# A change to a kernel

A Trainium2 kernel in raw Bass. Each change is traced through the code before it is run; then its result is given, and at the end why.

## The inputs

The reference program's inputs, by name, type and shape:

~~~text
x: float32 [32, 32, 512]
ctx_1024: float32 [32, 257, 512]
L0_xattn_Wq: float32 [512, 512]
L0_xattn_bq: float32 [512]
L0_xattn_Wk: float32 [512, 512]
L0_xattn_bk: float32 [512]
L0_xattn_Wv: float32 [512, 512]
L0_xattn_bv: float32 [512]
L0_xattn_Wo: float32 [512, 512]
L0_xattn_bo: float32 [512]
L0_xattn_raw_thresholds: float32 [16, 1, 1]
L0_attn_Wq: float32 [2, 8, 512, 64]
L0_attn_Wk: float32 [2, 8, 512, 64]
L0_attn_Wv: float32 [2, 8, 512, 64]
L0_attn_Wg: float32 [2, 512, 512]
L0_attn_Wo: float32 [2, 512, 512]
L0_attn_gn_scale: float32 [2, 512]
L0_attn_gn_bias: float32 [2, 512]
L0_attn_ln1_scale: float32 [2, 512]
L0_attn_ln1_bias: float32 [2, 512]
L0_attn_ln2_scale: float32 [2, 512]
L0_attn_ln2_bias: float32 [2, 512]
L0_attn_ffn_w1: float32 [2, 512, 2048]
L0_attn_ffn_w2: float32 [2, 2048, 512]
L0_ffn_router_w: float32 [8, 512]
L0_ffn_w_gate: float32 [8, 1024, 512]
L0_ffn_w_up: float32 [8, 1024, 512]
L0_ffn_w_down: float32 [8, 512, 1024]
~~~

## The kernel

This version passes the check below. Parts that the changes do not touch are left out, as marked.

~~~python
from contextlib import ExitStack
import numpy as np
import concourse.bass as bass
from concourse import mybir
F32 = mybir.dt.float32
F32R = mybir.dt.float32r
I32 = mybir.dt.int32
U32 = mybir.dt.uint32
ALU = mybir.AluOpType
ACT = mybir.ActivationFunctionType
AX = mybir.AxisListType
P = 128
D = 512
DC = D // P
NB, S = 32, 32
TOK = NB * S
NT = TOK // P
BPT = P // S
SK = 257
SKE = SK + 1
XH = 16
XD = D // XH
HPC = P // XD
# ... lines 24 to 31 left out
WS = 4
# ... lines 33 to 39 left out
PARTS = [(0, 0), (0, 1), (1, 0)]
VEC = {"bq": 0, "bk": 4, "bv": 8, "thr": 12, "head": 16}
NVEC = 20
def r(ap):
    return ap.bitcast(F32)
# ... lines 45 to 48 left out
def products(nc, out, terms, lhs, rhs, start=True):
    steps = [(t, a, b) for t in terms for a, b in PARTS]
    for n, (t, a, b) in enumerate(steps):
        last = nc.tensor.matmul(out, lhs(t, a), rhs(t, b), start=start and n == 0, stop=n == len(steps) - 1)
    return last
def build(nc, a, out, dbg=None):
    with ExitStack() as whole:
        def holder(stack):
            def sb(name, shape, dt=F32):
                return stack.enter_context(nc.sbuf_tensor(name, shape, dt))
            return sb
        taken = []
        def sem(name):
            taken.append(nc.alloc_semaphore(name))
            return taken[-1]
# ... lines 64 to 68 left out
        bank = [whole.enter_context(nc.psum_tensor(f"bank{i}", [P, 512], F32)) for i in range(8)]
        X = keep("X", [P, NT, D])
        ident = keep("ident", [P, P])
        vec = keep("vec", [P, NVEC])
# ... lines 73 to 75 left out
        cross_attention(nc, a, whole, holder, sem, bank, X, ident, vec, mhalf, x1_stats, xg)
        end_phase()
        A = keep("A", [P, NT, D])
        if dbg != "x1":
            yg = nc.dram_tensor("yg", (SLOTS, D), F32).ap()
            retention_layers(nc, a, whole, holder, sem, bank, X, A, ident, vec, mhalf, x1_stats)
            end_phase()
            if dbg is None or dbg == "x3":
                mixture(nc, a, out, whole, holder, sem, bank, X, A, ident, mhalf, xg, yg)
                return
            done = sem("dbg_done")
# ... lines 87 to 92 left out
        if dbg == "x1":
            done = sem("dbg_done")
# ... lines 95 to 100 left out
def cross_attention(nc, a, whole, holder, sem, bank, X, ident, vec, mhalf, x1_stats, xg):
    def col(name, c=0):
        return vec[:, VEC[name] + c:VEC[name] + c + 1]
    with ExitStack() as phase:
        sb = holder(phase)
        wk = sb("wk", [P, 2, DC, D], F32R)
# ... lines 107 to 116 stand in the diff
        ctx_hi, ctx_lo, zeroed = sem("ctx_hi"), sem("ctx_lo"), sem("zeroed")
        with ExitStack() as inner:
            sbi = holder(inner)
# ... lines 120 to 127 stand in the diff
            rstd = sbi("rstd", [P, NT])
            xh = sbi("xh", [P, 2, D])
            th = sbi("th", [P, 5, DC])
            x_in = [sem(f"x_in{i}") for i in range(2)]
            vec_in, id_in, cl_in, misc_in = sem("vec_in"), sem("id_in"), sem("cl_in"), sem("misc_in")
# ... lines 133 to 141 stand in the diff
                @block.sync
                def _(sp):
                    xv = a["x"].rearrange("(t p) d -> p t d", p=P)
                    sp.dma_start(X[:, 0:4, :], xv[:, 0:4, :]).then_inc(x_in[0], 16)
                    sp.dma_start(ident[:, :], a["ident"]).then_inc(id_in, 16)
                    sp.dma_start(X[:, 4:8, :], xv[:, 4:8, :]).then_inc(x_in[1], 16)
                    sp.dma_start(raw[0][:, :, :], weights[0][0]).then_inc(w_in[0], 16)
                    sp.dma_start(vec[:, :], a["vec"]).then_inc(vec_in, 16)
                    sp.dma_start(craw[:, :, :], a["ctx_last"]).then_inc(cl_in, 16)
                    for i in (1, 2):
# ... lines 152 to 162 stand in the diff
                    pool.wait_ge(half_set, 1)
                    for i in range(2):
                        pool.wait_ge(veps_ok, i + 1)
                        nc.gpsimd.tensor_tensor(rstd[:, 4 * i:4 * i + 4], veps[:, 4 * i:4 * i + 4], mhalf[:, 0:4], ALU.pow).then_inc(rstd_ok, 1)
                    nc.gpsimd.memset(r(ctx[0][:, :, :, SK:SKE]), 0.0).then_inc(zeroed, 1)
                    pool.wait_ge(ctx_hi, 1)
                    nc.gpsimd.tensor_tensor(ctx[0][:, 1, :, 0:SK], ctxraw[0][:, :, :], r(ctx[0][:, 0, :, 0:SK]), ALU.subtract).then_inc(ctx_lo, 1)
                @block.vector
                def _(dve):
                    for i in range(2):
# ... lines 173 to 180 left out
                        nc.vector.tensor_scalar(veps[:, 4 * i:4 * i + 4], mv[:, 4 * i:4 * i + 4, 1], 1e-5, None, ALU.add).then_inc(veps_ok, 1)
                    def normalise(t):
# ... lines 183 to 185 left out
                        nc.vector.tensor_scalar(xh[:, t % 2, :], X[:, t, :], mv[:, t, 0:1], rstd[:, t:t + 1],
                                                ALU.subtract, ALU.mult).then_inc(xh_ok, 1)
                    def turned_lo(t):
                        dve.wait_ge(xT_hi, t + 1)
                        nc.vector.tensor_tensor(xT[:, 1, :, t * P:(t + 1) * P], bank[t % 2][:, :].rearrange("p (c n) -> p c n", c=DC),
                                                r(xT[:, 0, :, t * P:(t + 1) * P]), ALU.subtract).then_inc(xT_lo, 1)
                    def weight_lo(i):
                        dve.wait_ge(w_hi, i + 1)
                        nc.vector.tensor_tensor(weights[i][1][:, 1, :, :], raw[i % 3][:, :, :], r(weights[i][1][:, 0, :, :]), ALU.subtract).then_inc(w_lo, 1)
                    def query_lo(n):
                        half, dc = n // 4, n % 4
                        dve.wait_ge(q_hi, n + 1)
                        hi = qT[:, 0, dc, half * 512:(half + 1) * 512]
                        nc.vector.scalar_tensor_tensor(qT[:, 1, dc, half * 512:(half + 1) * 512], bank[2 + n % 2][:, :], col("bq", dc),
                                                       r(hi), ALU.add, ALU.subtract).then_inc(q_lo, 1)
                    normalise(0)
                    normalise(1)
                    turned_lo(0)
                    normalise(2)
                    turned_lo(1)
                    normalise(3)
                    weight_lo(0)
                    turned_lo(2)
                    turned_lo(3)
                    dve.wait_ge(vec_in, 16)
                    for n in range(4):
                        normalise(4 + n)
                        query_lo(n)
# ... lines 214 to 228 stand in the diff
                    nc.vector.tensor_scalar(th[:, 1, :], raw_thr, 0.0, None, ALU.max).then_inc(th_dve, 1)
                    dve.wait_ge(th_act, 2)
                    dve.wait_ge(th_dve, 2)
                    nc.vector.tensor_tensor(th[:, 4, :], th[:, 1, :], th[:, 3, :], ALU.add).then_inc(th_dve, 1)
                    dve.wait_ge(th_dve, 3)
                    nc.vector.tensor_scalar(thr[:, :], th[:, 4, :], float(np.sqrt(np.float32(XD))), None, ALU.mult).then_inc(th_dve, 1)
                @block.scalar
                def _(act):
                    def weight_hi(i):
                        act.wait_ge(w_in[i], 16)
                        nc.scalar.activation(weights[i][1][:, 0, :, :], raw[i % 3][:, :, :], ACT.Copy).then_inc(w_hi, 1)
                    def turned_hi(t):
                        act.wait_ge(x_turned, t + 1)
                        nc.scalar.activation(xT[:, 0, :, t * P:(t + 1) * P], bank[t % 2][:, :].rearrange("p (c n) -> p c n", c=DC),
                                             ACT.Copy).then_inc(xT_hi, 1)
                    def query_hi(n):
                        half, dc = n // 4, n % 4
                        act.wait_ge(q_ps, n + 1)
                        nc.scalar.activation(qT[:, 0, dc, half * 512:(half + 1) * 512], bank[2 + n % 2][:, :], ACT.Identity,
                                             bias=col("bq", dc)).then_inc(q_hi, 1)
                    turned_hi(0)
                    turned_hi(1)
                    weight_hi(0)
                    turned_hi(2)
                    turned_hi(3)
                    act.wait_ge(vec_in, 16)
# ... lines 255 to 263 stand in the diff
                    query_hi(5)
                    act.wait_ge(ctx_in[0], 16)
                    nc.scalar.activation(ctx[0][:, 0, :, 0:SK], ctxraw[0][:, :, :], ACT.Copy).then_inc(ctx_hi, 1)
                    query_hi(6)
# ... lines 268 to 274 stand in the diff
                    nc.scalar.activation(th[:, 3, :], th[:, 2, :], ACT.Ln, bias=1.0).then_inc(th_act, 1)
                @block.tensor
                def _(pe):
                    pe.wait_ge(id_in, 16)
                    def turn(t):
# ... lines 280 to 283 left out
                        for c in range(DC):
                            last = nc.tensor.transpose(bank[t % 2][:, c * P:(c + 1) * P], xh[:, t % 2, c * P:(c + 1) * P], ident[:, :])
                        last.then_inc(x_turned, 1)
                    def query(n):
                        half, dc = n // 4, n % 4
                        if n >= 2:
                            pe.wait_ge(q_lo, n - 1)
                        products(nc, bank[2 + n % 2][:, :], range(DC), lambda c, h: wq[:, h, c, dc * P:(dc + 1) * P],
# ... lines 292 to 294 left out
                    pe.wait_ge(w_lo, 1)
                    pe.wait_ge(xT_lo, 4)
                    for n in range(4):
                        query(n)
                        turn(4 + n)
# ... lines 300 to 314 stand in the diff
            pr = sbi("pr", [P, DC, SKE])
            umax = sbi("umax", [P, DC])
            keepany = sbi("keepany", [P, DC])
            sc = sbi("sc", [P, DC])
            nb = sbi("nb", [P, DC])
# ... lines 320 to 337 stand in the diff
                @block.sync
                def _(sp):
                    def load(it, k):
                        b = BPT * it + k
                        sp.dma_start(ctxraw[k % 2][:, :, :], ctx_view[bass.ds(b, 1), :, :].rearrange("o p (c n) -> p (o c) n", c=DC)).then_inc(ctx_in[k % 2], 16)
                    ZT = SLOTS // P // NT
                    xg_tiles = xg.rearrange("(n p) d -> p n d", p=P)
                    for k in range(1, BPT):
# ... lines 346 to 350 left out
                    with sp.Fori(1, NT) as it:
                        for k in range(BPT):
                            sp.wait_ge(ctx_hi, BPT * it + k - 1)
                            sp.wait_ge(ctx_lo, BPT * it + k - 1)
                            load(it, k)
                        sp.dma_start(xg_tiles[:, bass.ds(ZT * (it - 1), ZT), :], zero[:, :].unsqueeze(1).broadcast_to([P, ZT, D])).then_inc(filled, 16)
                    rest = ZT * (NT - 1)
                    sp.dma_start(xg_tiles[:, rest:, :], zero[:, :].unsqueeze(1).broadcast_to([P, SLOTS // P - rest, D])).then_inc(filled, 16)
                    sp.wait_ge(filled, 16 * NT)
                @block.gpsimd
                def _(pool):
                    nc.gpsimd.memset(r(ctx[1][:, :, :, SK:SKE]), 0.0).then_inc(zeroed, 1)
                    nc.gpsimd.memset(zero[:, :], 0.0).then_inc(zeroed, 1)
                    def context_lo(it, k, b):
                        pool.wait_ge(ctx_hi, b + 1)
                        nc.gpsimd.tensor_tensor(ctx[k % 2][:, 1, :, 0:SK], ctxraw[k % 2][:, :, :], r(ctx[k % 2][:, 0, :, 0:SK]),
                                                ALU.subtract).then_inc(ctx_lo, 1)
                    def spread_q(b):
                        src = r(qT[:, :, :, :]).rearrange("p h c n -> p (h c) n")[:, :, bass.ds(b * S, S)]
                        nc.gpsimd.tensor_tensor(qbd[:, :, :, :].rearrange("p h c (g n) -> p (h c) g n", g=HPC),
                                                src.unsqueeze(2).broadcast_to([P, 2 * DC, HPC, S]),
                                                vec[:, VEC["head"]:VEC["head"] + HPC].unsqueeze(1).unsqueeze(3).broadcast_to([P, 2 * DC, HPC, S]),
                                                ALU.mult).then_inc(qbd_ok, 1)
                    def normalise(b):
                        pool.wait_ge(rsum_ok, b + 1)
# ... lines 376 to 383 stand in the diff
                            if not (first and k == 0):
                                pool.wait_ge(s_ps, DC * b)
                            spread_q(b)
                            if not (last and k == BPT - 1):
# ... lines 388 to 393 left out
                    def add_bias(t):
                        pool.wait_ge(x1_sum, t + 1)
                        xt = X[:, bass.ds(t, 1), :].rearrange("p o d -> p (o d)")
                        nc.gpsimd.tensor_tensor(xt, xt, bo_bc[:, :], ALU.add).then_inc(x1_ok, 1)
# ... lines 398 to 403 left out
                def _(act):
                    def context_hi(k, use, b):
                        act.wait_ge(ctx_in[k % 2], 16 * use)
                        nc.scalar.activation(ctx[k % 2][:, 0, :, 0:SK], ctxraw[k % 2][:, :, :], ACT.Copy).then_inc(ctx_hi, 1)
                    def exps(b):
                        act.wait_ge(soft_ok, 5 * b + 5)
                        for c in range(DC):
# ... lines 411 to 422 stand in the diff
                            b = BPT * it + k
                            begin = first and k == 0
                            if begin:
                                act.wait_ge(zeroed, 3)
                            for dc in range(DC):
                                act.wait_ge(k_ps, DC * b + dc + 1)
                                nc.scalar.activation(kT[:, 0, dc, :], bank[K_BANK[dc]][:, 0:SKE], ACT.Identity, bias=col("bk", dc)).then_inc(k_hi, 1)
                                if dc == 1 and k == 1 and not first:
                                    heads_hi(it - 1)
# ... lines 432 to 442 stand in the diff
                        body(it, False, False)
                    body(NT - 1, False, True)
                    turned(NB - 1)
                    heads_hi(NT - 1)
                @block.vector
                def _(dve):
                    def weigh(b):
                        for c in range(DC):
                            dve.wait_ge(ex_ok, DC * b + c + 1)
                            nc.vector.scalar_tensor_tensor(pr[:, c, 0:SK], u[:, c, 0:SK], floor[:, c:c + 1], ex[:, c, 0:SK],
                                                           ALU.is_gt, ALU.mult, accum_out=psums[:, c:c + 1]).then_inc(pr_ok, 1)
# ... lines 454 to 467 stand in the diff
                            nc.vector.tensor_scalar(u[:, c, 0:SK], bank[2 + c % 2][:, 0:SK], thr[:, c:c + 1], None,
# ... lines 469 to 480 stand in the diff
                        nc.vector.tensor_scalar(keepany[:, :], umax[:, :], 0.0, None, ALU.is_gt).then_inc(soft_ok, 1)
                        nc.vector.tensor_scalar(floor[:, :], umax[:, :], 0.0, NEG_HUGE, ALU.is_le, ALU.mult).then_inc(soft_ok, 1)
                        dve.wait_ge(soft_ok, n + 2)
                        nc.vector.tensor_scalar(sc[:, :], keepany[:, :], INV_SQRT_XD, None, ALU.mult).then_inc(soft_ok, 1)
                        dve.wait_ge(soft_ok, n + 3)
                        nc.vector.tensor_tensor(nb[:, :], sc[:, :], umax[:, :], ALU.mult).then_inc(soft_ok, 1)
                        dve.wait_ge(soft_ok, n + 4)
                        nc.vector.tensor_scalar(nb[:, :], nb[:, :], -1.0, None, ALU.mult).then_inc(soft_ok, 1)
                    def project_lo(t):
                        dve.wait_ge(oT_hi, t + 1)
                        nc.vector.tensor_tensor(oT_hl[:, 1, :, :], oT[:, :, :], r(oT_hl[:, 0, :, :]), ALU.subtract).then_inc(oT_lo, 1)
                    def add_x(t):
                        dve.wait_ge(o_ps, t + 1)
                        xt = X[:, bass.ds(t, 1), :].rearrange("p o d -> p (o d)")
                        nc.vector.tensor_tensor(xt, bank[7][:, :], xt, ALU.add).then_inc(x1_sum, 1)
                    def statistics(t):
                        dve.wait_ge(x1_ok, t + 1)
                        nc.vector.bn_stats(x1_stats[:, bass.ds(t, 1), :].rearrange("p o s -> p (o s)"),
                                           X[:, bass.ds(t, 1), :].rearrange("p o d -> p (o d)")).then_inc(x1_measured, 1)
                    def body(it, first):
                        for k in range(BPT):
                            b = BPT * it + k
                            begin = first and k == 0
                            if k == BPT - 1 and not first:
                                statistics(it - 1)
                            for dc in range(DC):
                                dve.wait_ge(k_hi, DC * b + dc + 1)
                                nc.vector.scalar_tensor_tensor(kT[:, 1, dc, :], bank[K_BANK[dc]][:, 0:SKE], col("bk", dc), r(kT[:, 0, dc, :]),
# ... lines 509 to 535 stand in the diff
                @block.tensor
                def _(pe):
                    def turn(b):
                        pe.wait_ge(pn_ok, b + 1)
                        for kt in range(2):
                            for c in range(DC):
# ... lines 542 to 559 stand in the diff
                            pe.wait_ge(k_lo, DC * b + c + 1)
                            if not (begin and c < 2):
                                pe.wait_ge(u_ok, DC * b + c - 1)
                            if c == 0:
                                pe.wait_ge(qbd_ok, b + 1)
                            products(nc, bank[2 + c % 2][:, 0:SKE], range(1), lambda _, h: qbd[:, h, c, :],
                                     lambda _, h: kT[:, h, c, :]).then_inc(s_ps, 1)
                    def project(t):
                        pe.wait_ge(oT_lo, t + 1)
                        products(nc, bank[7][:, :], range(DC), lambda c, h: oT_hl[:, h, c, :], lambda c, h: wo[:, h, c, :]).then_inc(o_ps, 1)
                    def body(it, first):
                        for k in range(BPT):
                            b = BPT * it + k
                            begin = first and k == 0
# ... lines 574 to 580 stand in the diff
                                pe.wait_ge(k_lo, DC * b + 1 + kt)
                                products(nc, bank[kt][:, :], range(DC), lambda c, h: ctx[k % 2][:, h, c, kt * P:(kt + 1) * P],
                                         lambda c, h: wv[:, h, c, :]).then_inc(v_ps, 1)
                            value(0)
                            if k == 1 and not first:
                                project(it - 1)
                            if not begin:
                                pe.wait_ge(k_lo, DC * b + DC)
# ... lines 589 to 592 left out
                            if not begin:
                                if not (first and k == 1):
                                    pe.wait_ge(oT_ok, HPC * (b - 1))
# ... lines 596 to 599 left out
                    turn(NB - 1)
                    pe.wait_ge(oT_ok, HPC * (NB - 1))
                    attend(BPT - 1, NB - 1, None)
                    project(NT - 1)
def retention_layers(nc, a, whole, holder, sem, bank, X, A, ident, vec, mhalf, x1_stats):
    with ExitStack() as phase:
        sb = holder(phase)
# ... lines 607 to 621 left out
        wv, wg, wo = (sba(n, [P, 2, DC, D], F32R) for n in ("r_wv", "r_wg", "r_wo"))
# ... lines 623 to 654 left out
        m = {n: sem("r_" + n) for n in names}
        w_in = [sem(f"r_w_in{i}") for i in range(WS)]
        f_in = [sem(f"r_f_in{i}") for i in range(FS)]
# ... lines 658 to 669 left out
        with nc.Block() as block:
            @block.sync
            def _(sp):
                sp.dma_start(rot[:, :, :], a["rot"]).then_inc(m["tab_in"], 16)
                sp.dma_start(decay[:, :, :, :], a["decay"]).then_inc(m["tab_in"], 16)
                with sp.Fori(0, L) as layer:
                    sp.wait_ge(m["f_hi"], 2 * FC * layer + FS)
                    sp.wait_ge(m["f_lo"], 2 * FC * layer + FS)
                    sp.dma_start(gn_bc[:, :, :], a["gn"][bass.ds(layer, 1), :, :, :].rearrange("o p k d -> p (o k) d")).then_inc(m["gn_in"], 16)
                    sp.dma_start(lnv[:, :, :, :], a["lnv"][bass.ds(layer, 1), :, :].rearrange("o p n -> p (o n)")).then_inc(m["gn_in"], 16)
                    for j in range(10):
                        if j >= WS:
                            sp.wait_ge(m["w_hi"], 10 * layer + j - WS + 1)
                            sp.wait_ge(m["w_lo"], 10 * layer + j - WS + 1)
                        sp.dma_start(wraw[j % WS][:, :, :], a["wa"][bass.ds(layer, 1), j, :, :].rearrange("o p (c n) -> p (o c) n", c=DC)).then_inc(w_in[j % WS], 16)
                    wait_alone(sp, m["w_hi"], 10 * layer + 10)
                    sp.wait_ge(m["w_lo"], 10 * layer + 10)
                    with sp.Fori(0, 2) as half:
                        with sp.Fori(0, FC // FS) as it:
                            for k in range(FS):
# ... lines 690 to 692 left out
                                sp.dma_start(fraw[k][:, :], a["wf"][bass.ds(layer, 1), bass.ds(FS * it + k, 1), :, :].rearrange("o q p n -> p (o q n)")).then_inc(f_in[k], 16)
            @block.gpsimd
            def _(pool):
# ... lines 696 to 703 left out
                with pool.Fori(0, L) as layer:
                    n0 = 8 * layer
                    def combine(n, j):
                        pool.wait_ge(m["rc_ok"], 4 * n + 2 * j + 2)
                        c4, s4, o4 = (split_halves(z[:, j, :]) for z in (rc, rs, qk))
                        nc.gpsimd.tensor_tensor(o4[:, :, 0, :], c4[:, :, 0, :], s4[:, :, 1, :], ALU.subtract).then_inc(m["qk_ok"], 1)
                        nc.gpsimd.tensor_tensor(o4[:, :, 1, :], c4[:, :, 1, :], s4[:, :, 0, :], ALU.add).then_inc(m["qk_ok"], 1)
                    pool.wait_ge(m["gn_in"], 32 * layer + 32)
                    def body(it, first, last):
                        for k in range(2):
# ... lines 714 to 724 left out
                            for j in range(2):
                                nc.gpsimd.tensor_tensor(sws[:, j, :], sw[:, :], gn_bc[:, j, :], ALU.mult).then_inc(m["sws_ok"], 1)
                            if end:
                                root(veps[:, 0:EARLY], rstd[:, 0:EARLY], EARLY, m["ve2_ok"], 2 * layer + 1, m["rs2_ok"])
                            for j in range(2):
                                pool.wait_ge(m["p_hi"], 2 * n + j + 1)
                                nc.gpsimd.tensor_tensor(p_hl[:, 1, j, :, :], pf[:, j, :, :], r(p_hl[:, 0, j, :, :]), ALU.subtract).then_inc(m["p_lo"], 1)
# ... lines 732 to 736 left out
            def _(act):
# ... lines 738 to 740 left out
                with act.Fori(0, L) as layer:
                    n0 = 8 * layer
                    def weights_hi(j):
                        if j == 4:
                            act.wait_ge(m["down_ps"], 2 * FC * layer + FS)
                        act.wait_ge(w_in[j % WS], 16 * len(range(j % WS, 10, WS)) * layer + 16 * (j // WS) + 16)
                        nc.scalar.activation(matrices[j // 2][:, 0, :, j % 2 * 256:(j % 2 + 1) * 256], wraw[j % WS][:, :, :], ACT.Copy).then_inc(m["w_hi"], 1)
# ... lines 748 to 836 left out
            def _(dve):
# ... lines 838 to 865 left out
                with dve.Fori(0, L) as layer:
                    n0 = 8 * layer
                    def weights_lo(j):
                        dve.wait_ge(m["w_hi"], 10 * layer + j + 1)
                        w, cols = matrices[j // 2], slice(j % 2 * 256, (j % 2 + 1) * 256)
                        nc.vector.tensor_tensor(w[:, 1, :, cols], wraw[j % WS][:, :, :], r(w[:, 0, :, cols]), ALU.subtract).then_inc(m["w_lo"], 1)
# ... lines 872 to 902 left out
                    def turned_lo(dst, bk, hi, rows=slice(0, P)):
                        return nc.vector.tensor_tensor(dst, bk[rows, :].rearrange("p (c n) -> p c n", c=DC), r(hi), ALU.subtract)
# ... lines 905 to 943 left out
                            nc.vector.tensor_tensor(vv[:, 1, :], bank[2][:, :], r(vv[:, 0, :]), ALU.subtract).then_inc(m["v_lo"], 1)
# ... lines 945 to 972 left out
                    def norm2_lo(t):
                        dve.wait_ge(m["x2_hi"], n0 + t + 1)
                        cols = slice(t * P, (t + 1) * P)
# ... lines 976 to 1157 left out
def mixture(nc, a, out, whole, holder, sem, bank, X, A, ident, mhalf, xg, yg):
    with ExitStack() as phase:
        sb = holder(phase)
# ... lines 1161 to 1163 left out
        with ExitStack() as inner:
            sbi = holder(inner)
            tab = sbi("tab", [P, 2 * P + NE + NE * NE + NG])
            upper, ones = tab[:, 0:P], tab[:, P:2 * P]
# ... lines 1168 to 1199 left out
            with nc.Block() as block:
# ... lines 1201 to 1220 left out
                def _(dve):
                    tiles = (range(0, NT // 2), range(NT // 2, NT))
                    def add(i):
# ... lines 1224 to 1317 left out
        with ExitStack() as inner:
# ... lines 1319 to 1321 left out
            raw = [sbi(f"e_raw{i}", [P, DC, 512]) for i in range(3)]
# ... lines 1323 to 1329 left out
            w_in = [sem(f"e_w_in{i}") for i in range(3)]
# ... lines 1331 to 1344 left out
            with nc.Block() as block:
# ... lines 1346 to 1387 left out
                def _(act):
# ... lines 1389 to 1413 left out
                    def store(g, n, first):
# ... lines 1415 to 1420 left out
                        act.dma_start(y_v[bass.ds(g, 1), :, :, :].rearrange("o p t d -> p (o t) d"), yb[:, :, :]).then_inc(m["y_out"], 16)
# ... lines 1422 to 1452 left out
                def _(dve):
                    def split_lo(g, pos):
                        dve.wait_ge(m["w_hi"], count(g, pos))
                        nc.vector.tensor_tensor(w[pos % 3][:, 1, :, :], raw[pos % 3][:, :, :], r(w[pos % 3][:, 0, :, :]), ALU.subtract).then_inc(m["w_lo"], 1)
                    def hidden(g, j):
# ... lines 1458 to 1460 left out
                        for t in range(2):
                            dve.wait_ge(m["si_ok"], 4 * g + 2 * j + t + 1)
                            nc.vector.tensor_tensor(hid[:, t, :], bank[2 + t][:, :], si[:, t, :], ALU.mult).then_inc(m["hid_ok"], 1)
                    def hidden_lo(g, j):
                        for t in range(2):
                            dve.wait_ge(m["h_hi"], 4 * g + 2 * j + t + 1)
                            nc.vector.tensor_tensor(hT[j][:, 1, 2 * t:2 * t + 2, :], hid[:, t, :].rearrange("p (c n) -> p c n", n=GT),
                                                    r(hT[j][:, 0, 2 * t:2 * t + 2, :]), ALU.subtract).then_inc(m["h_lo"], 1)
                    def x_lo(g):
                        for t in range(2):
                            dve.wait_ge(m["x_hi"], 2 * g + t + 1)
                            nc.vector.tensor_tensor(xT[:, 1, :, t * P:(t + 1) * P], bank[6 + t][:, :].rearrange("p (c n) -> p c n", c=DC),
                                                    r(xT[:, 0, :, t * P:(t + 1) * P]), ALU.subtract).then_inc(m["x_lo"], 1)
# ... lines 1474 to 1499 left out
                def _(pe):
                    def wide(g, pos, banks):
                        pe.wait_ge(m["w_lo"], count(g, pos))
# ... lines 1503 to 1506 left out
                    def down(n, pos, j):
                        pe.wait_ge(m["w_lo"], n)
# ... lines 1509 to 1546 left out
        with ExitStack() as inner:
            sbi = holder(inner)
            rows = sbi("rows", [P, NT, 2, D])
            got = [sem(f"c_got{t}") for t in range(NT)]
            part, summed, stored = sem("c_part"), sem("c_summed"), sem("c_stored")
            with nc.Block() as block:
                @block.gpsimd
                def _(pool):
                    for t in range(NT):
                        for k in range(2):
                            nc.gpsimd.indirect_dma_start(out=rows[:, t, k, :], out_offset=None, in_=yg[:, :],
                                                         in_offset=bass.IndirectOffsetOnAxis(ap=slot[:, k, t:t + 1], axis=0)).then_inc(got[t], 16)
                @block.vector
                def _(dve):
                    for t in range(NT):
                        dve.wait_ge(got[t], 32)
                        nc.vector.scalar_tensor_tensor(X[:, t, :], rows[:, t, 0, :], gate[:, 0, t:t + 1], X[:, t, :], ALU.mult, ALU.add).then_inc(part, 1)
                        dve.wait_ge(part, t + 1)
                        nc.vector.scalar_tensor_tensor(X[:, t, :], rows[:, t, 1, :], gate[:, 1, t:t + 1], X[:, t, :], ALU.mult, ALU.add).then_inc(summed, 1)
# ... lines 1566 to 1572 left out
def chunked(w):
    return np.ascontiguousarray(np.asarray(w).reshape(-1, P, w.shape[-1]).transpose(1, 0, 2))
def by_partition(v):
    return np.asarray(v).reshape(-1, P).T
def position_tables():
    f = np.float32
    base = (np.arange(0, E, 2, dtype=f) + f(0.4 * E)) / f(1.4 * E)
    pos = np.arange(S, dtype=f)
    scale = base[None, :] ** (pos[:, None] / f(256))
    angle = pos[:, None] * (f(1.0) / f(10000.0) ** (np.arange(E // 2, dtype=f) / f(E // 2)))[None, :]
    sin, cos = np.sin(angle), np.cos(angle)
    rot = np.stack([cos * scale, sin * scale, cos * (f(1) / scale), sin * (f(1) / scale)], axis=1)
    gammas = f(1.0) - f(2.0) ** (f(-5.0) - np.arange(H, dtype=f))
    tok = np.arange(P)
    diff = (tok[None, :] % S - tok[:, None] % S).astype(f)
    same = (tok[None, :] // S == tok[:, None] // S) & (diff >= 0)
    d = np.where(same[None], gammas[:, None, None] ** np.maximum(diff, 0)[None], f(0))
    decay = d.reshape(2, DC, P, P).transpose(2, 0, 1, 3)
    return np.tile(rot, (BPT, 1, 1)).astype(f), decay.astype(f)
def arrays_of(inputs):
    g = {k: np.asarray(v) for k, v in inputs.items()}
    out = {"x": g["x"].reshape(TOK, D)}
# ... lines 1595 to 1604 stand in the diff
    vecs = [by_partition(g["L0_xattn_" + k]) for k in ("bq", "bk", "bv")]
    vecs.append(np.repeat(thr.reshape(DC, HPC), XD, axis=1).T)
    vecs.append(np.repeat(np.eye(HPC, dtype=np.float32), XD, axis=0))
# ... lines 1608 to 1614 stand in the diff
    wa = np.concatenate([wq, wk, wv, g["L0_attn_Wg"], g["L0_attn_Wo"]], axis=2)
    out["wa"] = wa.reshape(L, DC, P, 10, 256).transpose(0, 3, 2, 1, 4).reshape(L, 10, P, DC * 256)
    w1 = g["L0_attn_ffn_w1"].reshape(L, DC, P, FC, P).transpose(0, 3, 2, 1, 4).reshape(L, FC, P, D)
    w2 = g["L0_attn_ffn_w2"].reshape(L, FC, P, D)
    out["wf"] = np.concatenate([w1, w2], axis=3)
    out["gn"] = np.broadcast_to(np.stack([g["L0_attn_gn_scale"], g["L0_attn_gn_bias"]], 1)[:, None], (L, P, 2, D))
# ... lines 1621 to 1623 left out
    for j in range(2):
        for w in (gt, up):
            pieces.append(w[:, 512 * j:512 * (j + 1), :].transpose(0, 2, 1).reshape(NE, DC, P, 512).transpose(0, 2, 1, 3))
    for j in range(2):
        pieces.append(down[:, :, 512 * j:512 * (j + 1)].transpose(0, 2, 1).reshape(NE, DC, P, D).transpose(0, 2, 1, 3))
    out["we"] = np.stack(pieces, axis=1).reshape(NE, PIECES, P, DC * 512)
    lnv = np.stack([g["L0_attn_" + k].reshape(L, DC, P) for k in ("ln1_scale", "ln1_bias", "ln2_scale", "ln2_bias")], axis=1)
    out["lnv"] = lnv.transpose(0, 3, 1, 2).reshape(L, P, 4 * DC)
    out["rw"] = chunked(g["L0_ffn_router_w"].T)
    col = lambda v: np.broadcast_to(v.astype(np.float32).reshape(-1), (P, v.size))
    i, e = np.arange(P), np.arange(NE)
# ... lines 1635 to 1648 left out
~~~

## The check

Each version is built for the chip and then run in the instruction-level simulator with its race detector on. The run must end, and the outputs must be finite and agree with the reference within bounds. A version can fail by a data race, a semaphore race, a deadlock, NaN or inf, wrong values, a read of memory that it has not written, or a refusal by the build. The simulator fills memory that was never written with NaN and refuses most reads of bytes that still belong to an earlier tile.

## Change 1, to the kernel above

~~~diff
--- before.py
+++ after.py
@@ -107,10 +107,11 @@
         wv = sb("wv", [P, 2, DC, D], F32R)
         wo = sb("wo", [P, 2, DC, D], F32R)
         qT = sb("qT", [P, 2, DC, TOK], F32R)
-        vlast = sb("vlast", [3 * NB, D], F32R)
+        vlast = sb("vlast", [P, DC, NB])
         thr = sb("thr", [P, DC])
         bo_bc = sb("bo_bc", [P, D])
-        eye32 = sb("eye32", [P, NB, 32])
+        own_q = sb("own_q", [P, S])
+        same_head = sb("same_head", [P, P])
         ctxraw = [sb("ctxraw0", [P, DC, SK])]
         ctx = [sb("ctx0", [P, 2, DC, SKE], F32R)]
         ctx_in = [sem("ctx_in0"), sem("ctx_in1")]
@@ -120,8 +121,7 @@
             xT = sbi("xT", [P, 2, DC, TOK], F32R)
             raw = [sbi(f"raw{i}", [P, DC, D]) for i in range(3)]
             wq = sbi("wq", [P, 2, DC, D], F32R)
-            craw = sbi("craw", [P, DC, P])
-            cl = sbi("cl", [P, 2, DC, P], F32R)
+            craw = sbi("craw", [P, DC, NB])
             stats = sbi("stats", [P, NT, 6])
             mv = sbi("mv", [P, NT, 2])
             veps = sbi("veps", [P, NT])
@@ -133,9 +133,9 @@
             w_in = [sem(f"w_in{i}") for i in range(4)]
             half_set, x_stats, x_aggr, veps_ok, rstd_ok = sem("half_set"), sem("x_stats"), sem("x_aggr"), sem("veps_ok"), sem("rstd_ok")
             xh_ok, x_turned, xT_hi, xT_lo = sem("xh_ok"), sem("x_turned"), sem("xT_hi"), sem("xT_lo")
-            w_hi, w_lo, cl_hi, cl_lo = sem("w_hi"), sem("w_lo"), sem("cl_hi"), sem("cl_lo")
+            w_hi, w_lo = sem("w_hi"), sem("w_lo")
             q_ps, q_hi, q_lo = sem("q_ps"), sem("q_hi"), sem("q_lo")
-            vl_ps, vl_hi, vl_lo = sem("vl_ps"), sem("vl_hi"), sem("vl_lo")
+            vl_ps, vl_ok = sem("vl_ps"), sem("vl_ok")
             th_act, th_dve = sem("th_act"), sem("th_dve")
             weights = [(a["xwq"], wq), (a["xwv"], wv), (a["xwk"], wk), (a["xwo"], wo)]
             with nc.Block() as block:
@@ -152,11 +152,12 @@
                         sp.dma_start(raw[i][:, :, :], weights[i][0]).then_inc(w_in[i], 16)
                     sp.dma_start(ctxraw[0][:, :, :], a["ctx"][0].rearrange("p (c n) -> p c n", c=DC)).then_inc(ctx_in[0], 16)
                     sp.dma_start(bo_bc[:, :], a["bo_bc"]).then_inc(misc_in, 16)
-                    sp.dma_start(eye32[:, :, :], a["eye32"]).then_inc(misc_in, 16)
+                    sp.dma_start(own_q[:, :], a["own_q"]).then_inc(misc_in, 16)
+                    sp.dma_start(same_head[:, :], a["same_head"]).then_inc(misc_in, 16)
                     sp.wait_ge(w_hi, 1)
                     sp.wait_ge(w_lo, 1)
                     sp.dma_start(raw[0][:, :, :], weights[3][0]).then_inc(w_in[3], 16)
-                    sp.wait_ge(misc_in, 32)
+                    sp.wait_ge(misc_in, 48)
                 @block.gpsimd
                 def _(pool):
                     nc.gpsimd.memset(mhalf[:, :], -0.5).then_inc(half_set, 1)
@@ -214,15 +215,11 @@
                         turned_lo(4 + n)
                     weight_lo(1)
                     query_lo(4)
-                    dve.wait_ge(cl_hi, 1)
-                    nc.vector.tensor_tensor(cl[:, 1, :, :], craw[:, :, :], r(cl[:, 0, :, :]), ALU.subtract).then_inc(cl_lo, 1)
                     query_lo(5)
                     weight_lo(2)
                     query_lo(6)
                     query_lo(7)
                     weight_lo(3)
-                    dve.wait_ge(vl_hi, 1)
-                    nc.vector.tensor_tensor(vlast[2 * NB:, :], bank[4][2 * NB:3 * NB, :], r(vlast[2 * NB:, :]), ALU.subtract).then_inc(vl_lo, 1)
                     dve.wait_ge(vec_in, 16)
                     raw_thr = vec[:, VEC["thr"]:VEC["thr"] + DC]
                     nc.vector.scalar_tensor_tensor(th[:, 0, :], raw_thr, -1.0, raw_thr, ALU.mult, ALU.max).then_inc(th_dve, 1)
@@ -255,9 +252,6 @@
                     for n in range(4):
                         query_hi(n)
                         turned_hi(4 + n)
-                        if n == 2:
-                            act.wait_ge(cl_in, 16)
-                            nc.scalar.activation(cl[:, 0, :, :], craw[:, :, :], ACT.Copy).then_inc(cl_hi, 1)
                     weight_hi(1)
                     query_hi(4)
                     weight_hi(2)
@@ -268,7 +262,7 @@
                     query_hi(7)
                     weight_hi(3)
                     act.wait_ge(vl_ps, 1)
-                    nc.scalar.activation(vlast[:, :], bank[4][0:3 * NB, :], ACT.Copy).then_inc(vl_hi, 1)
+                    nc.scalar.activation(vlast[:, :, :], bank[4][:, 0:DC * NB].rearrange("p (c n) -> p c n", c=DC), ACT.Copy).then_inc(vl_ok, 1)
                     act.wait_ge(th_dve, 1)
                     nc.scalar.activation(th[:, 2, :], th[:, 0, :], ACT.Exp, scale=-1.0).then_inc(th_act, 1)
                     act.wait_ge(th_act, 1)
@@ -300,15 +294,19 @@
                     pe.wait_ge(xT_lo, NT)
                     for n in range(4, 8):
                         query(n)
-                    pe.wait_ge(w_lo, 2)
-                    pe.wait_ge(cl_lo, 1)
-                    products(nc, bank[4][:, :], range(DC), lambda c, h: cl[:, h, c, :], lambda c, h: wv[:, h, c, :]).then_inc(vl_ps, 1)
+                    pe.wait_ge(w_in[1], 16)
+                    pe.wait_ge(cl_in, 16)
+                    for dc in range(DC):
+                        for c in range(DC):
+                            last = nc.tensor.matmul(bank[4][:, dc * NB:(dc + 1) * NB], raw[1][:, c, dc * P:(dc + 1) * P], craw[:, c, :],
+                                                    start=c == 0, stop=c == DC - 1)
+                    last.then_inc(vl_ps, 1)
         with ExitStack() as inner:
             sbi = holder(inner)
             ctxraw.append(sbi("ctxraw1", [P, DC, SK]))
             ctx.append(sbi("ctx1", [P, 2, DC, SKE], F32R))
             kT = sbi("kT", [P, 2, DC, SKE], F32R)
-            v = [sbi(f"v{i}", [P, 2, 2, D], F32R) for i in range(2)]
+            v = [sbi(f"v{i}", [P, 2, D]) for i in range(2)]
             qbd = sbi("qbd", [P, 2, DC, P], F32R)
             u = sbi("u", [P, DC, SKE])
             ex = sbi("ex", [P, DC, SKE])
@@ -320,18 +318,18 @@
             floor = sbi("floor", [P, DC])
             psums = sbi("psums", [P, DC])
             rsum = sbi("rsum", [P, DC])
-            plast = sbi("plast", [P, DC, 3, NB])
-            pT = sbi("pT", [P, 2, 2, DC, P], F32R)
-            pTl = sbi("pTl", [3 * NB, DC, P], F32R)
+            plast = sbi("plast", [P, DC, S])
+            pT = sbi("pT", [P, 2, DC, P])
+            olast = sbi("olast", [P, DC, S])
             oT = sbi("oT", [P, DC, P])
             zero = sbi("zero", [P, D])
             oT_hl = sbi("oT_hl", [P, 2, DC, P], F32R)
             k_ps, v_ps, s_ps, p_turned, pv_ps, o_ps = (sem(n) for n in ("k_ps", "v_ps", "s_ps", "p_turned", "pv_ps", "o_ps"))
-            k_hi, k_lo, v_hi, v_lo = (sem(n) for n in ("k_hi", "k_lo", "v_hi", "v_lo"))
+            k_hi, k_lo, v_ok = (sem(n) for n in ("k_hi", "k_lo", "v_ok"))
             u_ok, soft_ok, ex_ok, pr_ok, rsum_ok, pn_ok, plast_ok = (
                 sem(n) for n in ("u_ok", "soft_ok", "ex_ok", "pr_ok", "rsum_ok", "pn_ok", "plast_ok"))
-            pT_hi, pT_lo, oT_ok, oT_hi, oT_lo, x1_sum, x1_ok = (
-                sem(n) for n in ("pT_hi", "pT_lo", "oT_ok", "oT_hi", "oT_lo", "x1_sum", "x1_ok"))
+            pT_ok, spread_ps, olast_ok, oT_ok, oT_biased, oT_hi, oT_lo, x1_sum, x1_ok = (
+                sem(n) for n in ("pT_ok", "spread_ps", "olast_ok", "oT_ok", "oT_biased", "oT_hi", "oT_lo", "x1_sum", "x1_ok"))
             qbd_ok, filled, x1_measured = sem("qbd_ok"), sem("filled"), sem("x1_measured")
             ctx_view = a["ctx"]
             with nc.Block() as block:
@@ -376,8 +374,8 @@
                         nc.gpsimd.tensor_tensor(pr[:, :, 0:SK], pr[:, :, 0:SK], rsum[:, :].unsqueeze(2).broadcast_to([P, DC, SK]),
                                                 ALU.mult).then_inc(pn_ok, 1)
                         pool.wait_ge(pn_ok, b + 1)
-                        nc.gpsimd.tensor_tensor(plast[:, :, :, :], pr[:, :, SK - 1:SK].unsqueeze(3).broadcast_to([P, DC, 3, NB]),
-                                                eye32[:, bass.ds(b, 1), :].unsqueeze(1).broadcast_to([P, DC, 3, NB]), ALU.mult).then_inc(plast_ok, 1)
+                        nc.gpsimd.tensor_tensor(plast[:, :, :], pr[:, :, SK - 1:SK].broadcast_to([P, DC, S]),
+                                                own_q[:, :].unsqueeze(1).broadcast_to([P, DC, S]), ALU.mult).then_inc(plast_ok, 1)
                     def body(it, first, last):
                         for k in range(BPT):
                             b = BPT * it + k
@@ -411,12 +409,10 @@
                             nc.scalar.activation(ex[:, c, 0:SK], u[:, c, 0:SK], ACT.Exp, bias=nb[:, c:c + 1], scale=sc[:, c:c + 1]).then_inc(ex_ok, 1)
                     def turned(b):
                         for kt in range(2):
-                            act.wait_ge(p_turned, 3 * b + kt + 1)
-                            nc.scalar.activation(pT[:, 0, kt, :, :], bank[4 + kt][:, :].rearrange("p (c n) -> p c n", c=DC), ACT.Copy).then_inc(pT_hi, 1)
-                        act.wait_ge(p_turned, 3 * b + 3)
-                        nc.scalar.activation(pTl[:, :, :], bank[6][0:3 * NB, :].rearrange("p (c n) -> p c n", c=DC), ACT.Copy).then_inc(pT_hi, 1)
+                            act.wait_ge(p_turned, 2 * b + kt + 1)
+                            nc.scalar.activation(pT[:, kt, :, :], bank[4 + kt][:, :].rearrange("p (c n) -> p c n", c=DC), ACT.Copy).then_inc(pT_ok, 1)
                     def heads_hi(t):
-                        act.wait_ge(oT_ok, HPC * BPT * (t + 1))
+                        act.wait_ge(oT_biased, t + 1)
                         nc.scalar.activation(oT_hl[:, 0, :, :], oT[:, :, :], ACT.Copy).then_inc(oT_hi, 1)
                     def body(it, first, last):
                         for k in range(BPT):
@@ -432,11 +428,11 @@
                                 if dc == 1 and not (last and k == BPT - 1):
                                     context_hi(k + 1, 2 * it + (k + 1) // 2 + 1, b + 1)
                             act.wait_ge(v_ps, 2 * b + 1)
-                            nc.scalar.activation(v[k % 2][:, 0, 0, :], bank[0][:, :], ACT.Copy).then_inc(v_hi, 1)
+                            nc.scalar.activation(v[k % 2][:, 0, :], bank[0][:, :], ACT.Copy).then_inc(v_ok, 1)
                             if not begin:
                                 turned(b - 1)
                             act.wait_ge(v_ps, 2 * b + 2)
-                            nc.scalar.activation(v[k % 2][:, 0, 1, :], bank[1][:, :], ACT.Copy).then_inc(v_hi, 1)
+                            nc.scalar.activation(v[k % 2][:, 1, :], bank[1][:, :], ACT.Copy).then_inc(v_ok, 1)
                             exps(b)
                     body(0, True, False)
                     with act.Fori(1, NT - 1) as it:
@@ -454,14 +450,10 @@
                     def reciprocal(b):
                         dve.wait_ge(pr_ok, DC * (b + 1))
                         nc.vector.reciprocal(rsum[:, :], psums[:, :]).then_inc(rsum_ok, 1)
-                    def turned_lo(b):
-                        for kt in range(2):
-                            dve.wait_ge(pT_hi, 3 * b + kt + 1)
-                            nc.vector.tensor_tensor(pT[:, 1, kt, :, :], bank[4 + kt][:, :].rearrange("p (c n) -> p c n", c=DC),
-                                                    r(pT[:, 0, kt, :, :]), ALU.subtract).then_inc(pT_lo, 1)
-                        dve.wait_ge(pT_hi, 3 * b + 3)
-                        nc.vector.tensor_tensor(pTl[NB:2 * NB, :, :], bank[6][NB:2 * NB, :].rearrange("p (c n) -> p c n", c=DC),
-                                                r(pTl[NB:2 * NB, :, :]), ALU.subtract).then_inc(pT_lo, 1)
+                    def last_token(b):
+                        dve.wait_ge(spread_ps, b + 1)
+                        nc.vector.tensor_tensor(olast[:, :, :], bank[6][:, 0:P].rearrange("p (c n) -> p c n", c=DC),
+                                                vlast[:, :, bass.ds(b, 1)].broadcast_to([P, DC, S]), ALU.mult).then_inc(olast_ok, 1)
                     def threshold(b, cs):
                         for c in cs:
                             dve.wait_ge(s_ps, DC * b + c + 1)
@@ -469,12 +461,16 @@
                                                     ALU.subtract, ALU.max, accum_out=umax[:, c:c + 1]).then_inc(u_ok, 1)
                     def heads(k, b):
                         dve.wait_ge(pv_ps, b + 1)
+                        dve.wait_ge(olast_ok, b + 1)
                         for g in range(HPC):
                             rows = slice(g * XD, (g + 1) * XD)
                             nc.vector.tensor_tensor(oT[rows, :, k * S:(k + 1) * S],
                                                     bank[7][rows, :].rearrange("p (c n) -> p c n", c=DC)[:, :, g * S:(g + 1) * S],
-                                                    vec[rows, VEC["bv"]:VEC["bv"] + DC].unsqueeze(2).broadcast_to([XD, DC, S]),
-                                                    ALU.add).then_inc(oT_ok, 1)
+                                                    olast[rows, :, :], ALU.add).then_inc(oT_ok, 1)
+                    def bias_heads(t):
+                        dve.wait_ge(oT_ok, HPC * BPT * (t + 1))
+                        nc.vector.tensor_tensor(oT[:, :, :], oT[:, :, :], vec[:, VEC["bv"]:VEC["bv"] + DC].unsqueeze(2).broadcast_to([P, DC, P]),
+                                                ALU.add).then_inc(oT_biased, 1)
                     def softmax_terms(b):
                         n = 5 * b
                         dve.wait_ge(u_ok, DC * b + DC)
@@ -509,27 +505,25 @@
                                                                ALU.add, ALU.subtract).then_inc(k_lo, 1)
                                 if dc == 1 and k == 1 and not first:
                                     project_lo(it - 1)
-                            def value_lo(kt):
-                                dve.wait_ge(v_hi, 2 * b + kt + 1)
-                                nc.vector.tensor_tensor(v[k % 2][:, 1, kt, :], bank[kt][:, :], r(v[k % 2][:, 0, kt, :]), ALU.subtract).then_inc(v_lo, 1)
-                            value_lo(0)
                             if k == 1 and not first:
                                 add_x(it - 1)
                             threshold(b, (0, 1))
                             if not begin:
-                                turned_lo(b - 1)
-                            value_lo(1)
+                                last_token(b - 1)
                             threshold(b, (2, 3))
                             softmax_terms(b)
                             weigh(b)
                             reciprocal(b)
                             if not begin:
                                 heads((k - 1) % BPT, b - 1)
+                            if k == 0 and not first:
+                                bias_heads(it - 1)
                     body(0, True)
                     with dve.Fori(1, NT) as it:
                         body(it, False)
-                    turned_lo(NB - 1)
+                    last_token(NB - 1)
                     heads(BPT - 1, NB - 1)
+                    bias_heads(NT - 1)
                     project_lo(NT - 1)
                     add_x(NT - 1)
                     statistics(NT - 1)
@@ -542,18 +536,17 @@
                                 last = nc.tensor.transpose(bank[4 + kt][:, c * P:(c + 1) * P], pr[:, c, kt * P:(kt + 1) * P], ident[:, :])
                             last.then_inc(p_turned, 1)
                         pe.wait_ge(plast_ok, b + 1)
-                        for c in range(DC):
-                            last = nc.tensor.transpose(bank[6][0:3 * NB, c * P:(c + 1) * P], plast[:, c, :, :].rearrange("p k n -> p (k n)"), ident[:, :])
-                        last.then_inc(p_turned, 1)
+                        nc.tensor.matmul(bank[6][:, 0:P], same_head[:, :], plast[:, :, :].rearrange("p c n -> p (c n)"),
+                                         start=True, stop=True).then_inc(spread_ps, 1)
                     def attend(k, b, t_sum):
-                        pe.wait_ge(pT_lo, 3 * b + 3)
+                        pe.wait_ge(pT_ok, 2 * b + 2)
+                        pe.wait_ge(v_ok, 2 * b + 2)
                         if t_sum is not None:
                             pe.wait_ge(x1_sum, t_sum)
                         for c in range(DC):
                             cols = slice(c * P, (c + 1) * P)
-                            steps = [(lambda h, kt=kt: v[k % 2][:, h, kt, cols], lambda h, kt=kt: pT[:, h, kt, c, :]) for kt in range(2)]
-                            nc.tensor.matmul(bank[7][:, cols], vlast[:, cols], pTl[:, c, :], start=True, stop=False)
-                            last = products(nc, bank[7][:, cols], range(2), lambda s, h: steps[s][0](h), lambda s, h: steps[s][1](h), start=False)
+                            for kt in range(2):
+                                last = nc.tensor.matmul(bank[7][:, cols], v[k % 2][:, kt, cols], pT[:, kt, c, :], start=kt == 0, stop=kt == 1)
                         last.then_inc(pv_ps, 1)
                     def score(b, cs, begin):
                         for c in cs:
@@ -574,7 +567,7 @@
                             pe.wait_ge(ctx_lo, b + 1)
                             for dc in range(DC):
                                 if dc < 2 and not begin:
-                                    pe.wait_ge(v_lo, 2 * b - 1 + dc)
+                                    pe.wait_ge(v_ok, 2 * b - 1 + dc)
                                 products(nc, bank[K_BANK[dc]][:, 0:SKE], range(DC), lambda c, h: wk[:, h, c, dc * P:(dc + 1) * P],
                                          lambda c, h: ctx[k % 2][:, h, c, :]).then_inc(k_ps, 1)
                             def value(kt):
@@ -1595,10 +1588,7 @@
     ctx = g["ctx_1024"]
     cT = ctx.transpose(0, 2, 1).reshape(NB, DC, P, SK).transpose(0, 2, 1, 3)
     out["ctx"] = cT.reshape(NB, P, DC * SK)
-    last = np.zeros((P, DC, P), np.float32)
-    for i in range(3):
-        last[:, :, i * NB:(i + 1) * NB] = ctx[:, SK - 1, :].T.reshape(DC, P, NB).transpose(1, 0, 2)
-    out["ctx_last"] = last
+    out["ctx_last"] = ctx[:, SK - 1, :].T.reshape(DC, P, NB).transpose(1, 0, 2)
     for n, k in (("xwq", "Wq"), ("xwk", "Wk"), ("xwv", "Wv"), ("xwo", "Wo")):
         out[n] = chunked(g["L0_xattn_" + k].T)
     thr = g["L0_xattn_raw_thresholds"].reshape(XH)
@@ -1608,7 +1598,8 @@
     out["vec"] = np.concatenate(vecs, axis=1)
     out["bo_bc"] = np.broadcast_to(g["L0_xattn_bo"], (P, D))
     out["ident"] = np.eye(P, dtype=np.float32)
-    out["eye32"] = np.broadcast_to(np.eye(NB, 32, dtype=np.float32), (P, NB, 32))
+    out["own_q"] = np.tile(np.eye(S, dtype=np.float32), (HPC, 1))
+    out["same_head"] = np.kron(np.eye(HPC, dtype=np.float32), np.ones((XD, XD), np.float32))
     split = lambda w: w.transpose(0, 2, 1, 3).reshape(L, D, H, E // 2, 2).transpose(0, 1, 2, 4, 3).reshape(L, D, D)
     wq, wk = split(g["L0_attn_Wq"]), split(g["L0_attn_Wk"])
     wv = g["L0_attn_Wv"].transpose(0, 2, 1, 3).reshape(L, D, D)
~~~

### Trace

1. Hunks in order.
- `vlast` becomes fp32 [P, DC, NB]; `eye32` gives way to `own_q` [P, S] and `same_head` [P, P].
- `craw` shrinks to [P, DC, NB]; `cl` goes.
- `cl_hi`, `cl_lo`, `vl_hi`, `vl_lo` go; `vl_ok` is new.
- SP: three loads on `misc_in`, final wait 48.
- DVE, first block: the `cl` and `vlast` low halves go.
- ACT, first block: the `cl` copy goes; `vlast` is copied from `bank[4][:, 0:128]`.
- PE, first block: 16 fp32 matmuls from `raw[1]` and `craw` into bank 4.
- `v`, `pT` become single fp32; `plast` [P, DC, S]; `olast` is new; new semaphores `v_ok`, `pT_ok`, `spread_ps`, `olast_ok`, `oT_biased`.
- Pool: `plast` = last column of `pr` times `own_q`.
- ACT: `turned` counts 2 per batch; `heads_hi` waits `oT_biased`; the value copies increment `v_ok`.
- DVE: `turned_lo`, `value_lo` go; `last_token`, `bias_heads` are new; `heads` adds `olast`.
- PE: `turn` ends in one matmul to bank 6; `attend` runs two matmuls per `c`; keys wait `v_ok`.
- Host: `ctx_last`, `own_q`, `same_head`.

2. First block. `raw[1]` is loaded once (`for i in (1, 2)`; the fourth weight goes to `raw[0]`), and PE waits `w_in[1]` 16 and `cl_in` 16. The four groups in bank 4 run one after another on columns 0-31, 32-63, 64-95, 96-127. The Trainium skill, PSUM — Partial Sum Buffer, says a first matmul clears a bank's bits and not its data, so finished groups keep their sums. ACT reads after `vl_ps` 1 and covers only written columns. `misc_in` reaches 3 × 16 = 48, the value SP waits for, so only the full count meets it. All operands are fp32 in SBUF with output in PSUM.

3. Values. Partition p of `pr` is (head g, query s). `plast[p, c, n]` is the last probability where s = n. `same_head` sums over the 32 rows of a head, so `bank[6][m, (c n)]` holds the last probability of head m // 32, query n. Multiplying by `vlast[m, c, b]` gives the last-token term at the rows that `heads` reads with `olast[rows, :, :]`. In `attend`, lhsT `v[:, kt, cols]` has tokens on partitions, as does `pT[:, kt, c, :]`. The layouts agree.

4. Counts. `p_turned` gains 2 per `turn`; the waits are 1, 2 for b = 0 and 63, 64 for b = 31. `pT_ok` and `v_ok` gain 2 per batch; `attend(b)` waits 2b+2, 64 at the end. `bias_heads(t)` waits `oT_ok` 16(t+1): at it = 1, k = 0, `heads(3, 3)` has just brought it to 16. `oT_biased` runs 1 to 8. `heads_hi(it - 1)` at k = 1 waits `it`, produced at k = 0 of the same trip, whose `heads` needs `attend(4it - 1)` and `last_token(4it - 1)`. No cycle forms there.

5. Banks 0 and 1. Did `value_lo` carry an order? Keys of batch b wait `v_ok` 2b-1 and 2b, the ACT copies of batch b-1, now the only value readers. `value(kt)` waits `k_lo` 4b+1+kt, which follows `k_hi`. These banks stay ordered.

6. `pT`, `v`, banks 4-6. ACT `turned(b)` waits on `turn(b)`, which follows `attend(b-1)` on PE. The Trainium skill, TensorE: Matmul & The Clock Gate, states that matmuls start and end in program order, so the read of `pT` is over. `turn(b)` overwrites banks 4, 5 after `attend(b-1)` waited `pT_ok` 2b. Bank 6: is `last_token(b-1)` done before `turn(b)` writes? PE `attend(b-1)` no longer waits on it, but `turn(b)` waits `pn_ok` b+1, behind `rsum_ok` b+1, behind `pr_ok`, which DVE raises later in the same body than `last_token(b-1)`. Whether `K_BANK` includes bank 6 lies in left-out lines; `pe.wait_ge(k_lo, DC * b + DC)` before the turn points that way.

7. Following that: if a key of batch b+1 lands in bank 6, what orders it after `last_token(b-1)`? Before the change `attend` waited `pT_lo` 3b+3, which covered DVE's read of bank 6 and, through `pT_hi`, ACT's. That wait is now `pT_ok`, raised by ACT for banks 4 and 5 only. For b = 1: PE runs `turn(0)`, then later `attend(0)`, then the keys of batch 2. Its waits in between are `k_lo` 8, `u_ok`, `qbd_ok`, `v_ok`, `pT_ok`, `ctx_lo`. `k_lo` 8 and `u_ok` 5, 6 (from `score(1, ...)`, c = 2, 3: `DC * b + c - 1`) are raised by `threshold(1, (0, 1))` or earlier, before `last_token(0)` on DVE. No printed PE wait names `olast_ok`, a name that left-out lines could not hold since it is new. Nor does the key loop wait on any DVE semaphore: its only wait is `v_ok` for dc < 2, raised by ACT's value copies, whose last one for batch 1 precedes `exps(1)` and so carries nothing from DVE's soft-max.

8. Which banks can `K_BANK` hold? dc 0, 1 are banks 0, 1, from the `v_ok` and `k_lo` waits. For dc 2, 3 the key loop has no wait, so the bank was freed by an earlier PE wait. Banks 2, 3 are read by `threshold(b, (2, 3))` (`u_ok` 4b+3, 4b+4) with no printed PE wait before the next keys; bank 7 is read by `heads`, waited for only later in the next body. That leaves banks 4, 5, 6, all freed by the `pT_lo` wait, and the `k_lo` 4b+4 wait before `turn` fits this. Two of three are used; the definition is left out. With banks 4, 5 the `pT_ok` wait closes it. With bank 6 step 7 is a race. The printed lines do not decide this.

9. `olast` and `oT`. `last_token(b)` writes `olast` after `heads(b-1)` read it, both on DVE. Between them stands `spread_ps` b+1, from `turn(b)` in PE body b+1, whose wait is `oT_ok` HPC·(b_body - 1) = 4b before `attend(b)`. `heads(b-1)` raises `oT_ok` to 4b. Whether that wait precedes the turn is in lines 589-592 and 596-599, left out. DVE itself waits `k_hi` 4(b+1)+dc+1 and `s_ps` first; `score(b+1)` waits `k_lo` 4(b+1)+1, raised by a DVE instruction after `heads(b-1)`, so `s_ps` carries its completion back.

10. `bias_heads(t)` rewrites all of `oT` after `oT_ok` 16(t+1). The next write is `heads(0, 4t+4)` at k = 1, after `project_lo(t)`, which waited `oT_hi` t+1, behind `oT_biased`. `heads` waits `pv_ps`, from an `attend` after `project`, which waited `oT_lo`. Closed by `pe.wait_ge(oT_lo, t + 1)`. `plast` is rewritten by Pool after `rsum_ok` b+1, later on DVE than the `spread_ps` b wait. SBUF use shrinks.

11. Weighing. No fault is certain from the printed lines. The riskiest access is `last_token`'s read of bank 6, which lost the `pT_lo` wait. Against the next `turn` it is closed by `pe.wait_ge(pn_ok, b + 1)`; against the keys it is open only if `K_BANK` holds 6, while banks 4, 5 fit the waits equally and are closed by `pe.wait_ge(pT_ok, 2 * b + 2)`. The forecast is a pass, with a data race on bank 6 as the likeliest failure.

Verdict before the run: it passes the check (chance of passing: 66 in 100).

### Result

The version failed with a data race.

~~~text
RaceCondition: Single-core race (core 0)
WRITE(olast) without proper synchronization with prior op READ(olast) which is DVE instruction #806, but this WRITE is only synchronized with DVE instructions through #805.
Prior Instruction I-1533 : DVE TensorTensor wait:S[olast_ok]>=R[DVE_tmp_1452] out=[dt.float32@oT_set+64:[[512, 32], [128, 4], [1, 32]]] in=[dt.float32@bank7_set:[[512, 32], [128, 4], [1, 32]], dt.float32@olast_set:[[128, 32], [1, 128]]] op=AluOpType.add  update:S[oT_ok]++1
Current Instruction I-1540 : DVE TensorTensor wait:S[spread_ps]>=32 out=[dt.float32@olast_set:[[128, 128], [1, 128]]] in=[dt.float32@bank6_set:[[512, 128], [1, 128]], dt.float32@vlast_set+31:[[128, 128], [32, 4], [0, 32]]] op=AluOpType.mult  update:S[olast_ok]++1
~~~

## Trying a fix

The write I-1540 is `last_token(NB - 1)`: it waits `spread_ps` 32 and reads `vlast` at offset 31. The prior read, DVE #806, is in `heads(2, 30)`, whose output starts at column 64; the write is ordered only through #805. In the loop, `s_ps` of the next batch carries the completion of `heads` back through `k_lo`, as step 9 found, but no batch 32 exists. In the tail `spread_ps` 32 needs `pn_ok` and `plast_ok` 32, hence `rsum_ok` 32 from `reciprocal(31)`, which DVE issues before `heads(2, 30)`. The new `olast` buffer set this off. The repair must supply completion of that read: `oT_ok` is then 4 * 31 = 124. Only the tail needs it; a wait inside `last_token` would ask for count 0 at batch 0.

~~~diff
--- before.py
+++ after.py
@@ -522,4 +522,5 @@
                     with dve.Fori(1, NT) as it:
                         body(it, False)
+                    dve.wait_ge(oT_ok, HPC * (NB - 1))
                     last_token(NB - 1)
                     heads(BPT - 1, NB - 1)
~~~

The wait for 124 is met by the four increments of `heads(2, 30)` and needs nothing later, so no cycle forms, and the last read of `olast` is complete before the write. The remaining tail accesses have their own waits: `pv_ps` 32, `olast_ok` 32, `oT_ok` 128, `oT_hi` 8, `o_ps` 8, `x1_ok` 8. The run already passed the earlier batches. What remains is a fault in lines not yet reached or in the values, which is less likely than a pass. Chance of passing: 88 in 100.

The patched version passed the check.

The pass bears out the cause and shows no second fault in the simulator; the patched version was not run on a chip. The patch cures the fault: `last_token(NB - 1)` now starts after the last read of `olast` is complete. Moving `pe.wait_ge(oT_ok, HPC * (NB - 1))` before `turn(NB - 1)` would let `spread_ps` carry the same order, but would also make the transposes wait for `heads(2, 30)`.

## Why change 1 failed

The rule comes from the check: here, on DVE, a write needs a wait that covers the earlier read, or an explicit drain, even on one engine. The passing kernel ran `turned_lo(NB - 1)` here, which wrote nothing that `heads` read. The Trainium skill, VectorE: DVE Perf Modes, measures stale data between instructions for same-engine read-after-write; that is not this write-after-read, so harm on a chip is unsettled.

The trace in hindsight. Step 9 asked the right question and closed it for the loop only: "DVE itself waits `k_hi` 4(b+1)+dc+1 and `s_ps` first". That assumes a body b+1, and b = 31 has none.

Step 9 also said that the order of the `oT_ok` wait and the turn was "left out". That holds for the loop, but the tail is printed: `turn(NB - 1)`, then `pe.wait_ge(oT_ok, HPC * (NB - 1))`. Tracing b = 31 by hand would have shown that no printed wait closes the gap; only a wait for `oT_ok` 124 in left-out lines could have closed it, and the message shows that there is none. Step 11 does not weigh this access. Its forecast of a pass failed, and its riskiest access, `last_token`'s read of bank 6, was not the fault: the same instruction's write of `olast` was.

The bank 6 suspicion of steps 7 and 8 concerns lines that the patched version keeps unchanged, and the race detector reported nothing there; `K_BANK` is not printed.

To carry over. When a change adds a buffer that is read and then rewritten in a pipelined loop, trace the calls after the loop separately: the waits that order the rewrite inside the body may be absent there. For a compute reader with no explicit drain in between, check that the tail's wait leads back to the increment of the last reader or to that of a later compute instruction on its engine, not to an earlier one.
